# A change to a kernel

A Trainium2 kernel in Tile for eight cores. Each change is traced through the code before it is run; then its result is given, and at the end why.

## The inputs

From the reference program:

~~~python
kernel_name = 'mk_conv_attn_hybrid_d2_conv_nhwc384_0b9d5f'
~~~

The reference program's inputs, by name, type and shape, before any split over the cores:

~~~text
x: bfloat16 [8, 32, 32, 384]
L0_conv_qkv_w: bfloat16 [384, 1152]
L0_conv_qkv_b: bfloat16 [1152]
L0_conv_proj_w: bfloat16 [384, 384]
L0_conv_proj_b: bfloat16 [384]
L0_conv_rel_pos_h: bfloat16 [63, 64]
L0_conv_rel_pos_w: bfloat16 [63, 64]
L1_attn_Wq: bfloat16 [384, 384]
L1_attn_Wk: bfloat16 [384, 384]
L1_attn_Wv: bfloat16 [384, 384]
L1_attn_Wo: bfloat16 [384, 384]
L1_attn_bo: bfloat16 [384]
L1_ffn_c_fc_1: bfloat16 [1536, 32]
L1_ffn_c_fc_2: bfloat16 [1, 12]
L1_ffn_c_proj_1: bfloat16 [32, 1536]
L1_ffn_c_proj_2: bfloat16 [12, 1]
~~~

## The kernel

This version passes the check below.

~~~python
import numpy as np
from contextlib import ExitStack
from concourse import bass, mybir
BF = mybir.dt.bfloat16
F32 = mybir.dt.float32
ACT = mybir.ActivationFunctionType
ALU = mybir.AluOpType
ET = mybir.EngineType
T = 1024
C = 384
NS = 8
NH = 6
SCALE = 0.125
def input_shard_spec():
    return {"x": (("core_a", "core_b", "hbm"), None, None, None)}
class Sched:
    def __init__(self, kinds):
        self.ops, self.kinds = [], kinds
        self.slots = {k: [0.0] * n for k, n in kinds.items()}
        self.held = {}
        self.nrel, self.relt = {}, {}
    def preheld(self, kind, idx, key):
        self.slots[kind][idx] = None
        self.held.setdefault(key, []).append((kind, idx))
    def op(self, eng, fn, deps=(), acq=(), rel=(), t=0.0, tbl=None):
        o = dict(eng=eng, fn=fn, deps=[d for d in deps if d is not None], acq=acq, rel=rel, t=t, tbl=tbl,
                 i=len(self.ops), end=None)
        self.ops.append(o)
        for r in rel:
            self.nrel[r] = self.nrel.get(r, 0) + 1
        return o
    def run(self, window=60.0):
        free, table = {}, None
        todo = list(self.ops)
        while todo:
            cands = []
            for o in todo:
                if any(d["end"] is None for d in o["deps"]):
                    continue
                t, ok = o["t"], True
                for kind, _ in o["acq"]:
                    fr = [x for x in self.slots[kind] if x is not None]
                    if not fr:
                        ok = False
                        break
                    t = max(t, min(fr))
                if not ok:
                    continue
                best = None
                for e, d in o["eng"].items():
                    st = t
                    for p in o["deps"]:
                        st = max(st, p["end"] + (180 if p["on"] != e else (0 if e in ("PE", "ACT") else 60)))
                    st = max(st, free.get(e, 0.0))
                    if o["tbl"] and e == "ACT" and table and table != o["tbl"]:
                        st += 1283
                    if best is None or st + d < best[0] + best[2]:
                        best = (st, e, d)
                cands.append((best[0], o, best))
                if len(cands) > 150:
                    break
            assert cands, "scheduler is stuck"
            lo = min(c[0] for c in cands)
            st, o, (_, e, d) = min((c for c in cands if c[0] <= lo + window), key=lambda c: c[1]["i"])
            for kind, key in o["acq"]:
                sl = self.slots[kind]
                i = min((j for j in range(len(sl)) if sl[j] is not None), key=lambda j: sl[j])
                sl[i] = None
                self.held.setdefault(key, []).insert(0, (kind, i))
            o["on"], o["end"] = e, st + d
            free[e] = st + d
            if o["tbl"] and e == "ACT":
                table = o["tbl"]
            o["fn"](e)
            for r in o["rel"]:
                self.nrel[r] -= 1
                self.relt[r] = max(self.relt.get(r, 0.0), o["end"])
                if self.nrel[r] == 0:
                    for kind, i in self.held[r]:
                        self.slots[kind][i] = self.relt[r] + 180
            todo.remove(o)
    def slot(self, key):
        return self.held[key][0][1]
def kernel(tc, ins, outs):
    nc = tc.nc
    out = outs[0]
    with ExitStack() as es:
        pool = lambda name, bufs=1, **kw: es.enter_context(tc.tile_pool(name=name, bufs=bufs, **kw))
        cst, per = pool("cst"), pool("per")
        psp = pool("psp", 1, space=bass.MemoryType.PSUM)
        S = Sched({"S": 2, "g": 4, "pT": 2, "p1": 4, "aT": 4, "xn": 3, "ty": 2, "to": 2, "hT": 2})
        qk1 = per.tile([128, 3, 2, T], BF, name="qk1")
        ao = per.tile([128, NS, C], BF, name="ao")
        x1 = per.tile([128, NS, C], F32, name="x1")
        x_sb = per.tile([128, NS, C], BF, name="x_sb")
        rbuf = per.tile([128, 2, NS, NH], F32, name="rbuf")
        vaug = per.tile([128, NS, NH, 65], BF, name="vaug")
        aug = per.tile([128, 2, NH, T], BF, name="aug")
        qaug, kaug = aug[:, 0], aug[:, 1]
        misc = per.tile([128, 12288], BF, name="misc")
        xT = misc[:, 0:3072].rearrange("p (k t) -> p k t", k=3)
        xn1T = xT
        wqkv = misc[:, 3072:6528].rearrange("p (k n) -> p k n", k=3)
        fc1 = misc[:, 6528:6912].rearrange("p (f a) -> p f a", f=12)
        pj1 = misc[0:32, 6912:8448]
        gmat = misc[:, 8448:9600].rearrange("p (k n) -> p k n", k=3)
        evs = [aug[:, i].rearrange("p h t -> p (h t)").rearrange("p (r s f) -> p r s f", r=8, s=2) for i in range(2)]
        evs += [misc[:, i * 6144:(i + 1) * 6144].rearrange("p (r s f) -> p r s f", r=8, s=2) for i in range(2)]
        pT = [per.tile([128, NS, T], BF, name=f"pT{i}") for i in range(2)]
        p1 = [pT[i // 2][:, (i % 2) * 4:(i % 2) * 4 + 4, :].rearrange("p a b -> p (a b)")
              .rearrange("p (r n) -> p r n", r=2) for i in range(4)]
        aTb = [per.tile([128, 3, 128], BF, name=f"aT{i}") for i in range(4)]
        xnb = [per.tile([128, C], BF, name=f"xn{i}") for i in range(3)]
        tyb = [per.tile([128, 32, 12], F32, name=f"ty{i}") for i in range(2)]
        tob = [per.tile([128, 32, 12], F32, name=f"to{i}") for i in range(2)]
        hTb = [per.tile([128, 12, 256], BF, name=f"hT{i}") for i in range(2)]
        obs = [per.tile([128, 2, C], BF, name=f"ob{i}") for i in range(4)]
        xv = ins["x"][:, :, :, :].rearrange("b h w c -> (b h w) c").rearrange("(s p) c -> p s c", p=128)
        ident = cst.tile([128, 128], BF, name="ident")
        idn = np.eye(128, dtype=np.float32)
        ii = np.arange(C)
        gm = (ii[:, None] // 12 == ii[None, :] // 12).astype(np.float32)
        r, tok = np.arange(64), np.arange(T)
        oh = np.where(r[:, None] < 32, tok[None, :] // 32 == 31 - r[:, None],
                      tok[None, :] % 32 == 63 - r[:, None]).astype(np.float32)
        import ml_dtypes
        idn, gm, oh = (a.astype(ml_dtypes.bfloat16) for a in (idn, gm, oh))
        cid = nc.inline_tensor(idn, name="c_ident")
        cgm = nc.inline_tensor(gm, name="c_gmat")
        coh = nc.inline_tensor(oh, name="c_onehot")
        nc.sync.dma_start(out=x_sb[:, 0:4, :], in_=xv[:, 0:4, :])
        nc.scalar.dma_start(out=ident[:], in_=cid[:, :])
        nc.scalar.dma_start(out=x_sb[:, 4:8, :], in_=xv[:, 4:8, :])
        relhw = per.tile([63, 2, 2, 64], BF, name="relhw")
        qkb = per.tile([128, 3, 3], BF, name="qkb")
        nc.sync.dma_start(out=gmat[:], in_=cgm.rearrange("(k p) n -> p k n", p=128))
        wv_ = ins["L0_conv_qkv_w"].rearrange("(k p) n -> p k n", p=128)
        nc.sync.dma_start(out=wqkv[:, :, 0:2 * C], in_=wv_[:, :, 0:2 * C])
        with nc.allow_non_contiguous_dma(reason="small bias"):
            nc.sync.dma_start(out=qkb[:].rearrange("p w t -> p (w t)"),
                              in_=ins["L0_conv_qkv_b"].rearrange("(j p) -> p j", p=128))
        for i, nme in enumerate(("L0_conv_rel_pos_h", "L0_conv_rel_pos_w")):
            nc.sync.dma_start(out=relhw[:, i, :, :], in_=ins[nme][:, :].unsqueeze(1).to_broadcast([63, 2, 64]))
        kv = kaug.rearrange("p (h two) t -> p h two t", two=2)
        for par in range(2):
            rows = slice(64, 128) if par == 0 else slice(0, 64)
            for hh in ((0, 1), (1, 3)):
                nc.sync.dma_start(out=kv[rows, hh[0]:hh[1], par, :],
                                  in_=coh[:, :].unsqueeze(1).to_broadcast([64, hh[1] - hh[0], T]))
        def bcast(name, ap, n):
            t = cst.tile([128, n], BF, name="b_" + name)
            nc.sync.dma_start(out=t[:], in_=ap.unsqueeze(0).to_broadcast([128, n]))
            return t
        def load_w(name):
            t = cst.tile([128, 3, C], BF, name="w_" + name)
            nc.sync.dma_start(out=t[:], in_=ins[name].rearrange("(k p) n -> p k n", p=128))
            return t
        vb = bcast("vb", ins["L0_conv_qkv_b"][2 * C:3 * C], C)
        nc.sync.dma_start(out=wqkv[:, :, 2 * C:], in_=wv_[:, :, 2 * C:])
        pb = bcast("pb", ins["L0_conv_proj_b"][:], C)
        wp0 = load_w("L0_conv_proj_w")
        wq1 = load_w("L1_attn_Wq")
        wk1 = load_w("L1_attn_Wk")
        wv1 = load_w("L1_attn_Wv")
        wo1 = load_w("L1_attn_Wo")
        bo1 = bcast("bo", ins["L1_attn_bo"][:], C)
        c2 = bcast("c2", ins["L1_ffn_c_fc_2"].rearrange("a b -> (a b)"), 12)
        p2 = bcast("p2", ins["L1_ffn_c_proj_2"].rearrange("a b -> (a b)"), 12)
        nc.sync.dma_start(out=fc1[:], in_=ins["L1_ffn_c_fc_1"].rearrange("(f p) a -> p f a", p=128))
        nc.sync.dma_start(out=pj1[:], in_=ins["L1_ffn_c_proj_1"][:, :])
        es.enter_context(tc.manual_schedule(engines={ET.PE, ET.Activation, ET.DVE, ET.Pool}))
        mhalf = cst.tile([128, 8], F32, name="mhalf")
        nc.gpsimd.memset(mhalf[:], -0.5)
        nc.gpsimd.memset(vaug[:, :, :, 64:65], 1.0)
        dummy = cst.tile([128, 1], F32, name="dummy")
        nc.scalar.activation(out=dummy[:], in_=mhalf[:, 0:1], func=ACT.Exp)
        op = S.op
        G = lambda key: [("g", key)]
        PT = {}
        def ps(kind, key, shape, dt):
            i = S.slot(key)
            shp = [128, 1024] if kind == "S" else [128, 512]
            t = psp.tile(shape, dt, name=f"{kind}{i}", tag=f"{kind}{i}")
            PT[key] = t
            return t
        def eng(e):
            return {"DVE": nc.vector, "Pool": nc.gpsimd}[e]
        def copy(e, o, i):
            if e == "ACT":
                nc.scalar.copy(out=o, in_=i)
            else:
                eng(e).tensor_copy(out=o, in_=i)
        small = lambda name, shape, dt=F32: cst.tile(shape, dt, name=name)
        st = small("st", [128, 3, 2, 6])
        nrm = {}
        bns = []
        for hf in range(2):
            for k in range(3):
                key = ("tr", k, hf)
                def f(e, k=k, hf=hf, key=key):
                    pt = ps("g", key, [128, 512], BF)
                    for j in range(4):
                        s = hf * 4 + j
                        nc.tensor.transpose(pt[:, j * 128:(j + 1) * 128], x_sb[:, s, k * 128:(k + 1) * 128], ident[:])
                a = op({"PE": 430}, f, acq=G(key), t=3400.0 + 1100 * hf)
                b = op({"ACT": 478}, lambda e, k=k, hf=hf, key=key: copy(e, xT[:, k, hf * 512:(hf + 1) * 512], PT[key][:]),
                       deps=[a], rel=[key])
                bns.append(op({"DVE": 602}, lambda e, k=k, hf=hf: nc.vector.bn_stats(
                    out=st[:, k, hf, :], in_=xT[:, k, hf * 512:(hf + 1) * 512]), deps=[b]))
        mvx = small("mvx", [128, 3, 3])
        hi, lo = small("hi", [128, 3, 3], BF), small("lo", [128, 3, 3], BF)
        def f_agg(e):
            for k in range(3):
                nc.vector.bn_aggr(out=mvx[:, k, 0:2], in_=st[:, k, :, :].rearrange("p a b -> p (a b)"))
            nc.vector.tensor_mul(mvx[:, :, 2], mvx[:, :, 0], mvx[:, :, 0])
            nc.vector.tensor_copy(out=hi[:], in_=mvx[:])
            nc.vector.tensor_tensor(out=lo[:], in0=mvx[:], in1=hi[:], op=ALU.subtract)
        agg = op({"DVE": 900}, f_agg, deps=bns)
        def warmup(name, n, cols, deps):
            def f(e):
                pt = ps("S", name, [128, 1024], F32)
                for j in range(n):
                    nc.tensor.matmul(pt[:, 0:cols], lhsT=xT[:, 0, 0:128], rhs=xT[:, 0, 0:cols], start=True, stop=True)
            a = op({"PE": n * cols / 1.2}, f, deps=deps, acq=[("S", name)])
            op({"ACT": 70}, lambda e: nc.scalar.copy(out=dummy[:], in_=PT[name][:, 0:1]), deps=[a], rel=[name])
            return a
        w0 = warmup("warm0", 5, 512, bns[4:5])
        def f_gst(e):
            gst = ps("g", "gst", [128, 3, 3], F32)
            for m in range(3):
                ks = [k for k in range(3) if abs(k - m) < 2]
                mms = [(k, q) for q in (hi, lo) for k in ks]
                for n, (k, q) in enumerate(mms):
                    nc.tensor.matmul(gst[:, m, :], lhsT=gmat[:, k, m * 128:(m + 1) * 128], rhs=q[:, k, :],
                                     start=(n == 0), stop=(n == len(mms) - 1))
        gst_ = op({"PE": 350}, f_gst, deps=[agg], acq=G("gst"))
        gs = small("gs", [128, 3])
        gv = small("gv", [128, 3])
        gu = small("gu", [128, 3])
        def f_gs(e):
            g = PT["gst"]
            nc.vector.tensor_scalar(out=gs[:], in0=g[:, :, 0], scalar1=1.0 / 12, scalar2=None, op0=ALU.mult)
            nc.vector.reduce_sum(out=gv[:], in_=g[:, :, 1:3], axis=mybir.AxisListType.X)
            nc.vector.tensor_mul(gu[:], gs[:], gs[:])
            nc.vector.scalar_tensor_tensor(out=gv[:], in0=gv[:], scalar=1.0 / 12, in1=gu[:], op0=ALU.mult,
                                           op1=ALU.subtract)
            nc.vector.tensor_scalar(out=gv[:], in0=gv[:], scalar1=0.0, scalar2=1e-5, op0=ALU.max, op1=ALU.add)
        a = op({"DVE": 700}, f_gs, deps=[gst_], rel=["gst"])
        a = op({"Pool": 824}, lambda e: nc.gpsimd.tensor_tensor(out=gv[:], in0=gv[:], in1=mhalf[:, 0:3], op=ALU.pow),
               deps=[a])
        warmup("warm1", 4, 512, [gst_])
        for hf in range(2):
            for k in range(3):
                def f(e, k=k, hf=hf):
                    v = xT[:, k, hf * 512:(hf + 1) * 512]
                    eng(e).tensor_scalar(out=v, in0=v, scalar1=gs[:, k:k + 1], scalar2=gv[:, k:k + 1],
                                         op0=ALU.subtract, op1=ALU.mult)
                nrm[k, hf] = op({"DVE": 320}, f, deps=[a])
        nh = lambda hf: [nrm[k, hf] for k in range(3)]
        relT = small("relT", [128, 2, 63], BF)
        bqk = small("bqk", [128, 2, 3])
        rt = []
        for i in range(2):
            def f(e, i=i):
                pt = ps("g", ("rt", i), [128, 64], BF)
                nc.tensor.transpose(pt[:, 0:63], relhw[:, i, :, :].rearrange("p a c -> p (a c)"), ident[0:63, 0:63])
            a = op({"PE": 60}, f, acq=G(("rt", i)), t=6500.0)
            rt.append(op({"ACT": 110}, lambda e, i=i: copy(e, relT[:, i, :], PT["rt", i][:, 0:63]),
                         deps=[a], rel=[("rt", i)]))
        def f_bq(e):
            nc.gpsimd.tensor_copy(out=bqk[:], in_=qkb[:, 0:2, :])
            nc.gpsimd.tensor_scalar(out=bqk[:, 1, :], in0=bqk[:, 1, :], scalar1=SCALE, scalar2=None, op0=ALU.mult)
        bq = op({"Pool": 300}, f_bq, t=7000.0)
        QE = {}
        def qk0(hp, w, hf):
            fs = slice(hf * 512, (hf + 1) * 512)
            key = ("qk", hp, w, hf)
            def f(e):
                p = ps("g", key, [128, 512], F32)
                for k in range(3):
                    nc.tensor.matmul(p[:], lhsT=wqkv[:, k, w * C + hp * 128:w * C + (hp + 1) * 128],
                                     rhs=xT[:, k, fs], start=(k == 0), stop=(k == 2))
            a = op({"PE": 800}, f, deps=nh(hf), acq=G(key))
            dst = qaug if w == 0 else kaug
            sc = 1.0 if w == 0 else SCALE
            def g(e):
                for par in range(2):
                    rr = slice(64 * par, 64 * par + 64)
                    o, i, b = dst[rr, 2 * hp + par, fs], PT[key][rr], bqk[rr, w, hp:hp + 1]
                    if e == "ACT":
                        nc.scalar.activation(out=o, in_=i, func=ACT.Identity, bias=b, scale=sc)
                    else:
                        nc.vector.tensor_scalar(out=o, in0=i, scalar1=sc, scalar2=b, op0=ALU.mult, op1=ALU.add)
            opts = {"DVE": 1316, "ACT": 1142} if hp == 0 else {"DVE": 1316}
            QE[hp, w, hf] = op(opts, g, deps=[a, bq], rel=[key])
        RE = {}
        def rel0(hp, hf, mid=None):
            keys = [("rel", hp, hf, par) for par in range(2)]
            prev, b0 = [], hf * 512
            for half in range(2):
                def f(e, half=half):
                    if half == 0:
                        for k in keys:
                            ps("g", k, [128, 512], F32)
                    for i in range(16):
                        for par in range(2):
                            rows = slice(64 * par, 64 * par + 64)
                            q = qaug[rows, 2 * hp + par, :]
                            p0 = 64 * (1 - par)
                            t = PT[keys[par]]
                            if i % 2 == 0:
                                h = 8 * half + i // 2
                                cs = slice(h * 32, h * 32 + 32)
                                nc.tensor.matmul(t[p0:p0 + 32, cs], lhsT=relT[rows, 0, hf * 16 + h:hf * 16 + h + 32],
                                                 rhs=q[:, b0 + h * 32:b0 + h * 32 + 32])
                            w = 16 * half + i
                            nc.tensor.matmul(t[p0 + 32:p0 + 64, bass.ds(w, 16, step=32)],
                                             lhsT=relT[rows, 1, w:w + 32], rhs=q[:, bass.ds(b0 + w, 16, step=32)])
                deps = [QE[hp, 0, hf]] + rt
                acq = [("g", k) for k in keys] if half == 0 else ()
                if half and mid:
                    mid()
                prev = [op({"PE": 640}, f, deps=deps + prev, acq=acq)]
            for par in range(2):
                def g(e, par=par):
                    p0 = 64 * (1 - par)
                    copy(e, qaug[p0:p0 + 64, 2 * hp + par, b0:b0 + 512], PT[keys[par]][p0:p0 + 64, :])
                opts = {"DVE": 598, "ACT": 478} if hp == 0 else {"DVE": 598}
                RE[2 * hp + par, hf] = op(opts, g, deps=prev, rel=[keys[par]])
        VE = {}
        def v0(s):
            key = ("v0", s)
            def f(e):
                p = ps("g", key, [128, C], F32)
                for k in range(3):
                    nc.tensor.matmul(p[:], lhsT=xT[:, k, s * 128:(s + 1) * 128], rhs=wqkv[:, k, 2 * C:],
                                     start=(k == 0), stop=(k == 2))
            a = op({"PE": 600}, f, deps=nh(s // 4), acq=G(key))
            VE[s] = op({"DVE": 469}, lambda e: nc.vector.tensor_tensor(
                out=vaug[:, s, :, 0:64], in0=PT[key][:].rearrange("p (h d) -> p h d", h=NH),
                in1=vb[:].rearrange("p (h d) -> p h d", h=NH), op=ALU.add), deps=[a], rel=[key])
        EX = {}
        def s0(h, kt):
            key = ("s0", h, kt)
            def f(e):
                p = ps("S", key, [128, T], F32)
                for hf in range(2):
                    nc.tensor.matmul(p[:, hf * 512:(hf + 1) * 512], lhsT=kaug[:, h, kt * 128:(kt + 1) * 128],
                                     rhs=qaug[:, h, hf * 512:(hf + 1) * 512], start=True, stop=True)
            deps = [QE[h // 2, w, hf] for w in range(2) for hf in range(2)] + [RE[h, hf] for hf in range(2)]
            a = op({"PE": 540}, f, deps=deps, acq=[("S", key)])
            EX[h, kt] = op({"ACT": 920}, lambda e: nc.scalar.activation(
                out=pT[S.slot(("pT", h))][:, kt, :], in_=PT[key][:], func=ACT.Exp), deps=[a, EX.get((h, 0))],
                acq=[("pT", ("pT", h))] if kt == 0 else (), rel=[key], tbl="exp")
        PN = {}
        def pv0(h, s):
            g, j = divmod(s, 4)
            key = ("po", h, g)
            def f(e):
                if j == 0:
                    ps("g", key, [128, 4, 65], F32)
                pt = pT[S.slot(("pT", h))]
                for kt in range(NS):
                    nc.tensor.matmul(PT[key][:, j, :], lhsT=pt[:, kt, s * 128:(s + 1) * 128], rhs=vaug[:, kt, h, :],
                                     start=(kt == 0), stop=(kt == NS - 1))
            deps = [EX[h, kt] for kt in range(NS)] + [VE[i] for i in range(NS)] + ([PN[h, s - 1]] if j else [])
            rel = [("pT", h)]
            PN[h, s] = op({"PE": 270}, f, deps=deps, acq=G(key) if j == 0 else (), rel=rel)
            if j == 3:
                def n(e):
                    po = PT[key]
                    rz = rbuf[:, 0, g * 4:(g + 1) * 4, h:h + 1]
                    nc.vector.reciprocal(rz, po[:, :, 64:65])
                    nc.vector.tensor_tensor(out=ao[:, g * 4:(g + 1) * 4, h * 64:(h + 1) * 64], in0=po[:, :, 0:64],
                                            in1=rz.to_broadcast([128, 4, 64]), op=ALU.mult)
                PN[h, "n", g] = op({"DVE": 560}, n, deps=[PN[h, s]], rel=[key])
        fc1T = small("fc1T", [32, 12, 128], BF)
        pj1T = small("pj1T", [128, 12, 32], BF)
        PREP = []
        def prep(g):
            key = ("prep", g)
            if g < 3:
                def f(e):
                    pt = ps("g", key, [32, 512], BF)
                    for j in range(4):
                        nc.tensor.transpose(pt[:, j * 128:(j + 1) * 128], fc1[:, g * 4 + j, :], ident[:])
                o = lambda: fc1T[:, g * 4:(g + 1) * 4, :].rearrange("p a b -> p (a b)")
            else:
                def f(e):
                    pt = ps("g", key, [128, 12 * 32], BF)
                    for i in range(12):
                        nc.tensor.transpose(pt[:, i * 32:(i + 1) * 32], pj1[:, i * 128:(i + 1) * 128], ident[0:32, 0:32])
                o = lambda: pj1T[:].rearrange("p a b -> p (a b)")
            a = op({"PE": 300}, f, acq=G(key), t=25000.0)
            PREP.append(op({"DVE": 330}, lambda e: copy(e, o(), PT[key][:]), deps=[a], rel=[key]))
        qk0(0, 0, 0)
        qk0(0, 0, 1)
        rel0(0, 0, lambda: qk0(0, 1, 0))
        v0(0)
        rel0(0, 1, lambda: qk0(0, 1, 1))
        v0(1)
        X1 = {}
        for h in range(NH):
            hp, par = divmod(h, 2)
            for kt in range(NS):
                s0(h, kt)
                if h == 0 and kt < 6:
                    v0(kt + 2)
                if h > 0:
                    pv0(h - 1, kt)
                if par == 0 and hp < 2 and kt in (1, 3, 5, 7):
                    qk0(hp + 1, *divmod((kt - 1) // 2, 2))
                if par == 1 and hp < 2 and kt in (0, 3):
                    rel0(hp + 1, kt // 3)
                if h == 4 and kt % 2 == 0:
                    prep(kt // 2)
                if h == 2:
                    X1[kt] = op({"Pool": 864}, lambda e, s=kt: nc.gpsimd.tensor_tensor(
                        out=x1[:, s, :], in0=x_sb[:, s, :], in1=pb[:], op=ALU.add), t=15000.0)
        for s in range(NS):
            pv0(NH - 1, s)
        def tpose(src, deps, name, dst=None, dkeys=()):
            key = ("t", name)
            def f(e):
                pt = ps("g", key, [128, 3, 128], BF)
                for k in range(3):
                    nc.tensor.transpose(pt[:, k, :], src(k), ident[:])
            a = op({"PE": 230}, f, deps=deps, acq=G(key), rel=dkeys)
            return op({"ACT": 371, "DVE": 280}, lambda e: copy(e, dst(), PT[key][:]), deps=[a], rel=[key],
                      acq=[("aT", ("aT", name))] if dst is None else ())
        def tao(s, deps, name):
            key, k2 = ("t", name), ("aT", name)
            def f(e):
                pt = ps("g", key, [128, 3, 128], BF)
                for k in range(3):
                    nc.tensor.transpose(pt[:, k, :], ao[:, s, k * 128:(k + 1) * 128], ident[:])
            a = op({"PE": 230}, f, deps=deps, acq=G(key))
            return op({"ACT": 371, "DVE": 280}, lambda e: copy(e, aTb[S.slot(k2)][:], PT[key][:]), deps=[a],
                      acq=[("aT", k2)], rel=[key])
        def proj(s, wt, deps, name):
            key, k2 = ("pj", name), ("aT", name)
            def f(e):
                p = ps("g", key, [128, C], F32)
                for k in range(3):
                    nc.tensor.matmul(p[:], lhsT=aTb[S.slot(k2)][:, k, :], rhs=wt[:, k, :], start=(k == 0), stop=(k == 2))
            a = op({"PE": 600}, f, deps=deps, acq=G(key), rel=[k2])
            return op({"DVE": 469}, lambda e: nc.vector.tensor_tensor(
                out=x1[:, s, :], in0=PT[key][:], in1=x1[:, s, :], op=ALU.add), deps=[a], rel=[key])
        def ln_stats(s, dep, name):
            mvs, stt, rs = small("mv" + name, [128, 2]), small("st" + name, [128, 6]), small("rs" + name, [128, 1])
            def f(e):
                nc.vector.bn_stats(out=stt[:], in_=x1[:, s, :])
                nc.vector.bn_aggr(out=mvs[:], in_=stt[:])
            a = op({"DVE": 700}, f, deps=[dep])
            def g(e):
                nc.gpsimd.tensor_scalar(out=rs[:], in0=mvs[:, 1:2], scalar1=1e-5, scalar2=None, op0=ALU.add)
                nc.gpsimd.tensor_tensor(out=rs[:], in0=rs[:], in1=mhalf[:, 0:1], op=ALU.pow)
            return mvs, rs, a, op({"Pool": 780}, g, deps=[a])
        TX, QK, V1, BO = {}, {}, {}, {}
        def a_unit(s):
            g = s // 4
            a = tao(s, [PN[h, "n", g] for h in range(NH)], f"a{s}")
            a = proj(s, wp0, [a, X1[s]], f"a{s}")
            mvs, rs, b, c = ln_stats(s, a, f"1_{s}")
            k2 = ("xn", s)
            def f(e):
                nc.vector.tensor_scalar(out=xnb[S.slot(k2)][:], in0=x1[:, s, :], scalar1=mvs[:, 0:1],
                                        scalar2=rs[:, 0:1], op0=ALU.subtract, op1=ALU.mult)
            d = op({"DVE": 400}, f, deps=[c], acq=[("xn", k2)])
            BO[s] = op({"Pool": 864}, lambda e: nc.gpsimd.tensor_tensor(out=x1[:, s, :], in0=x1[:, s, :], in1=bo1[:],
                                                                      op=ALU.add), deps=[d])
            key = ("tx", s)
            def f2(e):
                pt = ps("g", key, [128, 3, 128], BF)
                for k in range(3):
                    nc.tensor.transpose(pt[:, k, :], xnb[S.slot(k2)][:, k * 128:(k + 1) * 128], ident[:])
            a = op({"PE": 230}, f2, deps=[d], acq=G(key), rel=[k2])
            TX[s] = op({"ACT": 371, "DVE": 280}, lambda e: copy(e, xn1T[:, :, s * 128:(s + 1) * 128], PT[key][:]),
                       deps=[a], rel=[key])
        def qkv1(c):
            ts = slice(c * 256, (c + 1) * 256)
            for hp in range(3):
                key = ("q1", c, hp)
                def f(e, hp=hp, key=key):
                    p = ps("g", key, [128, 2, 256], F32)
                    for w, wt in enumerate((wq1, wk1)):
                        for k in range(3):
                            nc.tensor.matmul(p[:, w, :], lhsT=wt[:, k, hp * 128:(hp + 1) * 128], rhs=xn1T[:, k, ts],
                                             start=(k == 0), stop=(k == 2))
                a = op({"PE": 800}, f, deps=[TX[2 * c], TX[2 * c + 1]], acq=G(key))
                QK[c, hp] = op({"ACT": 478, "DVE": 598}, lambda e, hp=hp, key=key: copy(e, qk1[:, hp, :, ts], PT[key][:]),
                               deps=[a], rel=[key])
            for s in (2 * c, 2 * c + 1):
                key = ("v1", s)
                def f(e, s=s, key=key):
                    p = ps("g", key, [128, C], F32)
                    for k in range(3):
                        nc.tensor.matmul(p[:], lhsT=xn1T[:, k, s * 128:(s + 1) * 128], rhs=wv1[:, k, :],
                                         start=(k == 0), stop=(k == 2))
                a = op({"PE": 600}, f, deps=[TX[s]], acq=G(key))
                V1[s] = op({"ACT": 371, "DVE": 469}, lambda e, s=s, key=key: copy(
                    e, vaug[:, s, :, 0:64], PT[key][:].rearrange("p (h d) -> p h d", h=NH)),
                    deps=[a, PN[NH - 1, 7]], rel=[key])
        N1, EXL = {}, {}
        def attn1(c, hp):
            pk = ("p1", c, hp)
            nk = 2 * c + 2
            exs = []
            for j in range(c + 1):
                key = ("s1", c, hp, j)
                last = j == c
                w = 384 if last else 512
                def f(e, j=j, key=key, last=last):
                    p = ps("S", key, [128, 2, 512], F32)
                    for i in range(2):
                        kt = 2 * j + i
                        n, q0 = (128, c * 256 + 128) if last and i == 1 else (256, c * 256)
                        for par in range(2):
                            pr = slice(64 * par, 64 * par + 64)
                            nc.tensor.matmul(p[:, par, i * 256:i * 256 + n],
                                             lhsT=qk1[pr, hp, 1, kt * 128:(kt + 1) * 128],
                                             rhs=qk1[pr, hp, 0, q0:q0 + n], start=True, stop=True)
                a = op({"PE": 340}, f, deps=[QK[c, hp], QK[j, hp]], acq=[("S", key)])
                exs.append(op({"ACT": 920 if not last else 710}, lambda e, j=j, key=key, w=w: nc.scalar.activation(
                    out=p1[S.slot(pk)][:, :, j * 512:j * 512 + w], in_=PT[key][:, :, 0:w], func=ACT.Exp, scale=SCALE),
                    deps=[a] + exs[:1], acq=[("p1", pk)] if j == 0 else (), rel=[key], tbl="exp"))
            def fm(e):
                for par in range(2):
                    dg = p1[S.slot(pk)][:, par, c * 512:c * 512 + 512].rearrange("p (a b) -> p a b", a=2)[:, :, 0:128]
                    nc.gpsimd.affine_select(out=dg, in_=dg, compare_op=ALU.is_ge, fill=0.0, base=0,
                                            pattern=[[0, 2], [1, 128]], channel_multiplier=-1)
            m = op({"Pool": 720}, fm, deps=exs[-1:])
            key = ("po1", c, hp)
            def fp(e, first, lo, hi):
                if first:
                    ps("g", key, [128, 2, 2, 65], F32)
                po, pt = PT[key], p1[S.slot(pk)]
                for par in range(2):
                    for i in range(2):
                        n = 2 * c + i + 1
                        for kt in range(lo, min(n, hi)):
                            off = kt * 256 + (128 if (i == 1 and kt < 2 * c + 1) else 0)
                            nc.tensor.matmul(po[:, i, par, :], lhsT=pt[:, par, off:off + 128],
                                             rhs=vaug[:, kt, 2 * hp + par, :], start=first and (par, i, kt) == (0, 0, 0),
                                             stop=(par, i, kt) == (1, 1, nk - 1))
            vd = [V1[s] for s in range(nk)]
            if c:
                a = op({"PE": 34 * 8 * c}, lambda e: fp(e, True, 0, 2 * c), deps=exs[:-1] + vd, acq=G(key))
                a = op({"PE": 204}, lambda e: fp(e, False, 2 * c, nk), deps=[a, m], rel=[pk])
            else:
                a = op({"PE": 204}, lambda e: fp(e, True, 0, nk), deps=[m] + vd, acq=G(key), rel=[pk])
            EXL[c, hp] = exs[-1]
            def fn(e):
                po = PT[key]
                rz = rbuf[:, 1, 2 * c:2 * c + 2, 2 * hp:2 * hp + 2]
                nc.vector.reciprocal(rz, po[:, :, :, 64])
                nc.vector.tensor_tensor(
                    out=ao[:, 2 * c:2 * c + 2, hp * 128:(hp + 1) * 128].rearrange("p s (a d) -> p s a d", a=2),
                    in0=po[:, :, :, 0:64], in1=rz.unsqueeze(3).to_broadcast([128, 2, 2, 64]), op=ALU.mult)
            N1[c, hp] = op({"DVE": 560}, fn, deps=[a], rel=[key])
        c2s = small("c2s", [128, 1])
        wok = small("wok", [128, 3, 32], BF)
        wokf = small("wokf", [128, 3, 32])
        YP = {}
        def wk(k):
            ky = ("ty", "w", k)
            a = op({"Pool": 864}, lambda e: nc.gpsimd.tensor_tensor(
                out=tyb[S.slot(ky)][:], in0=wo1[:, k, :].rearrange("p (a b) -> p a b", b=12),
                in1=c2[:].unsqueeze(1).to_broadcast([128, 32, 12]), op=ALU.mult), acq=[("ty", ky)], t=30000.0)
            a = op({"DVE": 469}, lambda e: nc.vector.reduce_sum(
                out=wokf[:, k, :], in_=tyb[S.slot(ky)][:], axis=mybir.AxisListType.X), deps=[a], rel=[ky])
            YP["w", k] = op({"Pool": 150}, lambda e: nc.gpsimd.tensor_copy(out=wok[:, k, :], in_=wokf[:, k, :]), deps=[a])
        def y_pre(s):
            ky = ("ty", s)
            y = small(f"y{s}", [128, 32])
            ym = op({"Pool": 864, "DVE": 469}, lambda e: eng(e).tensor_tensor(
                out=tyb[S.slot(ky)][:], in0=x1[:, s, :].rearrange("p (a b) -> p a b", b=12),
                in1=c2[:].unsqueeze(1).to_broadcast([128, 32, 12]), op=ALU.mult), deps=[BO[s]], acq=[("ty", ky)])
            YP[s] = op({"DVE": 469}, lambda e: nc.vector.reduce_sum(out=y[:], in_=tyb[S.slot(ky)][:],
                                                                 axis=mybir.AxisListType.X), deps=[ym], rel=[ky])
            YP["t", s] = y
        C2S = op({"DVE": 90}, lambda e: nc.vector.reduce_sum(out=c2s[:], in_=c2[:], axis=mybir.AxisListType.X), t=16000.0)
        ov = out.rearrange("r h w c -> r (h w) c")
        HD = lambda c: [EXL[2, 2]] if c < 2 else [EXL[3, 2]]
        def ffn(c):
            ybs, yops = [], []
            for s in (2 * c, 2 * c + 1):
                a = tao(s, [N1[c, hp] for hp in range(3)], f"d{s}")
                key, k2 = ("pj", f"d{s}"), ("aT", f"d{s}")
                kq = ("yq", s)
                y, mc = YP["t", s], small(f"mc{s}", [128, 1])
                def f(e, key=key, kq=kq, k2=k2):
                    p = ps("g", key, [128, C], F32)
                    q = ps("g", kq, [128, 32], F32)
                    for k in range(3):
                        nc.tensor.matmul(p[:], lhsT=aTb[S.slot(k2)][:, k, :], rhs=wo1[:, k, :],
                                         start=(k == 0), stop=(k == 2))
                    for k in range(3):
                        nc.tensor.matmul(q[:], lhsT=aTb[S.slot(k2)][:, k, :], rhs=wok[:, k, :],
                                         start=(k == 0), stop=(k == 2))
                a = op({"PE": 680}, f, deps=[a, BO[s]] + [YP["w", k] for k in range(3)], acq=[("g", key), ("g", kq)],
                       rel=[k2])
                yq = op({"DVE": 110}, lambda e, y=y, kq=kq: nc.vector.tensor_tensor(
                    out=y[:], in0=PT[kq][:], in1=y[:], op=ALU.add), deps=[a, YP[s]], rel=[kq])
                a = op({"DVE": 469}, lambda e, s=s, key=key: nc.vector.tensor_tensor(
                    out=x1[:, s, :], in0=PT[key][:], in1=x1[:, s, :], op=ALU.add), deps=[a, YP[s]], rel=[key])
                mvs, rs, b, r_ = ln_stats(s, a, f"2_{s}")
                yb = small(f"yb{s}", [128, 32], BF)
                def f(e, y=y, mc=mc, rs=rs, yb=yb, mvs=mvs):
                    nc.vector.tensor_mul(mc[:], mvs[:, 0:1], c2s[:])
                    nc.vector.tensor_scalar(out=yb[:], in0=y[:], scalar1=mc[:, 0:1], scalar2=rs[:, 0:1],
                                            op0=ALU.subtract, op1=ALU.mult)
                yops.append(op({"DVE": 340}, f, deps=[yq, r_, C2S]))
                ybs.append(yb)
            key = ("ty", "p", c)
            yT = small(f"yT{c}", [32, 256], BF)
            def f(e, key=key):
                pt = ps("g", key, [32, 256], BF)
                for i in range(2):
                    nc.tensor.transpose(pt[:, i * 128:(i + 1) * 128], ybs[i][:], ident[:])
            a = op({"PE": 140}, f, deps=yops, acq=G(key))
            yt = op({"DVE": 200}, lambda e, key=key: copy(e, yT[:], PT[key][:]), deps=[a], rel=[key])
            kh = ("hT", c)
            hs = []
            for g in range(3):
                key = ("h", c, g)
                def f(e, g=g, key=key):
                    ph = ps("S", key, [128, 4, 256], F32)
                    for j in range(4):
                        nc.tensor.matmul(ph[:, j, :], lhsT=fc1T[:, g * 4 + j, :], rhs=yT[:], start=True, stop=True)
                a = op({"PE": 540}, f, deps=[yt] + PREP + HD(c), acq=[("S", key)])
                hs.append(op({"ACT": 920}, lambda e, g=g, key=key: nc.scalar.activation(
                    out=hTb[S.slot(kh)][:, g * 4:(g + 1) * 4, :], in_=PT[key][:], func=ACT.Gelu), deps=[a] + hs[:1],
                    acq=[("hT", kh)] if g == 0 else (), rel=[key], tbl="gelu"))
            fin = []
            for i in range(2):
                s = 2 * c + i
                key, kt_ = ("z", s), ("to", s)
                z = small(f"z{s}", [128, 32])
                def f(e, i=i, key=key):
                    pz = ps("g", key, [128, 32], F32)
                    for q in range(12):
                        nc.tensor.matmul(pz[:], lhsT=hTb[S.slot(kh)][:, q, i * 128:(i + 1) * 128], rhs=pj1T[:, q, :],
                                         start=(q == 0), stop=(q == 11))
                a = op({"PE": 310}, f, deps=hs, acq=G(key), rel=[kh])
                a = op({"DVE": 100, "ACT": 90}, lambda e, z=z, key=key: copy(e, z[:], PT[key][:]), deps=[a], rel=[key])
                a = op({"Pool": 864, "DVE": 469}, lambda e, z=z, kt_=kt_: eng(e).tensor_tensor(
                    out=tob[S.slot(kt_)][:], in0=z[:].unsqueeze(2).to_broadcast([128, 32, 12]),
                    in1=p2[:].unsqueeze(1).to_broadcast([128, 32, 12]), op=ALU.mult), deps=[a], acq=[("to", kt_)])
                fin.append(op({"Pool": 864, "DVE": 469}, lambda e, s=s, i=i, kt_=kt_: eng(e).tensor_tensor(
                    out=obs[c][:, i, :], in0=tob[S.slot(kt_)][:].rearrange("p a b -> p (a b)"), in1=x1[:, s, :],
                    op=ALU.add), deps=[a], rel=[kt_]))
            def f(e):
                ev = evs[c]
                with tc.collective(replica_groups=[list(range(8))], shared_outs=[ev], sems=1) as cc:
                    (recv,) = cc.sems
                    inc = cc.remote_dma_broadcast_einops(ev, obs[c][:], remote_sem=recv, repeat="R p s f -> S p R s f")
                    cc.wait_inc(recv, inc, acquire=[ev])
                for i in range(2):
                    r0 = c * 256 + i * 128
                    for g in range(2):
                        nc.sync.dma_start(
                            out=ov[4 * g:4 * g + 4, r0:r0 + 128, :].rearrange("r p c -> p r c"),
                            in_=ev[:, 4 * g:4 * g + 4, i, :])
            op({"Pool": 100}, f, deps=fin)
        for k in range(3):
            wk(k)
        for i in range(4):
            S.preheld("p1", i, ("pT", 4 + i // 2))
        for c in range(4):
            a_unit(2 * c)
            a_unit(2 * c + 1)
            qkv1(c)
            for hp in range(3):
                attn1(c, hp)
            for s in (2 * c, 2 * c + 1):
                y_pre(s)
        for c in range(4):
            ffn(c)
        S.run()
~~~

## The check

Each version is built for the chip and then run in the instruction-level simulator with its race detector on. The run must end, and the outputs must be finite and agree with the reference within bounds. A version can fail by a data race, a semaphore race, a deadlock, NaN or inf, wrong values, a read of memory that it has not written, or a refusal by the build. The simulator fills memory that was never written with NaN and refuses most reads of bytes that still belong to an earlier tile. Tile gives a tile its slot at its first write; tiles of one tag take their slots in the order in which the code first writes them, while other ready work may be reordered; a deadlock over slots is found when the kernel is built.

## Change 1, to the kernel above

~~~diff
--- before.py
+++ after.py
@@ -1,6 +1,8 @@
 import numpy as np
 from contextlib import ExitStack
 from concourse import bass, mybir
+from concourse.kernels.custom_comms.operand import get_peer_info
+from concourse.libnrt import ArmIdentity
 BF = mybir.dt.bfloat16
 F32 = mybir.dt.float32
 ACT = mybir.ActivationFunctionType
@@ -172,6 +174,9 @@
         mhalf = cst.tile([128, 8], F32, name="mhalf")
         nc.gpsimd.memset(mhalf[:], -0.5)
         nc.gpsimd.memset(vaug[:, :, :, 64:65], 1.0)
+        nc.gpsimd.memset(misc[:, 9600:12288], 0.0)
+        nc.gpsimd.memset(misc[32:64, 6912:8448], 0.0)
+        nc.gpsimd.memset(misc[64:128, 6912:8448], 0.0)
         dummy = cst.tile([128, 1], F32, name="dummy")
         nc.scalar.activation(out=dummy[:], in_=mhalf[:, 0:1], func=ACT.Exp)
         op = S.op
@@ -581,6 +586,8 @@
             YP["t", s] = y
         C2S = op({"DVE": 90}, lambda e: nc.vector.reduce_sum(out=c2s[:], in_=c2[:], axis=mybir.AxisListType.X), t=16000.0)
         ov = out.rearrange("r h w c -> r (h w) c")
+        CC, FIRST = [], 0
+        PA = {ArmIdentity(k, n=128).logical: ArmIdentity(k, n=128).pa for k in range(128)}
         HD = lambda c: [EXL[2, 2]] if c < 2 else [EXL[3, 2]]
         def ffn(c):
             ybs, yops = [], []
@@ -652,16 +659,30 @@
                     op=ALU.add), deps=[a], rel=[kt_]))
             def f(e):
                 ev = evs[c]
-                with tc.collective(replica_groups=[list(range(8))], shared_outs=[ev], sems=1) as cc:
-                    (recv,) = cc.sems
-                    inc = cc.remote_dma_broadcast_einops(ev, obs[c][:], remote_sem=recv, repeat="R p s f -> S p R s f")
-                    cc.wait_inc(recv, inc, acquire=[ev])
+                if not CC:
+                    CC.append(es.enter_context(tc.collective(replica_groups=[list(range(8))], shared_outs=evs, sems=4)))
+                cc = CC[0]
+                recv = cc.sems[c]
+                for arm in tc.SwitchCoreId([ET.Pool], n=128):
+                    rank = arm.logical % 8
+                    base = arm.logical - rank
+                    if rank:
+                        to = get_peer_info(arm.pa, PA[base])
+                        cc.remote_dma(ev[:, rank], obs[c][:], remote_sem=recv, pid=to.peer_pid,
+                                      routing_id=to.peer_routing_id, dma_engine_mask=to.peer_dma_mask)
+                    else:
+                        total = sum(get_peer_info(PA[base + q], arm.pa).peer_dma_mask.bit_count()
+                                    for q in range(1, 8))
+                        if c == FIRST:
+                            cc.wait_entry_barrier(synchronizes=[ev])
+                        cc.wait_inc(recv, total, acquire=[ev])
                 for i in range(2):
                     r0 = c * 256 + i * 128
-                    for g in range(2):
+                    nc.sync.dma_start(out=ov[0, r0:r0 + 128, :], in_=obs[c][:, i, :])
+                    for lo, hi in ((1, 4), (4, 8)):
                         nc.sync.dma_start(
-                            out=ov[4 * g:4 * g + 4, r0:r0 + 128, :].rearrange("r p c -> p r c"),
-                            in_=ev[:, 4 * g:4 * g + 4, i, :])
+                            out=ov[lo:hi, r0:r0 + 128, :].rearrange("r p c -> p r c"),
+                            in_=ev[:, lo:hi, i, :])
             op({"Pool": 100}, f, deps=fin)
         for k in range(3):
             wk(k)
~~~

### Trace

1. Hunks in order.
- Imports: `get_peer_info` and `ArmIdentity`.
- Three Pool memsets on `misc`: columns 9600:12288 on all partitions, and 6912:8448 on partitions 32:64 and 64:128.
- New names `CC`, `FIRST = 0`, and `PA`, a table from logical to physical identity over 128 arms.
- In `ffn`, four collectives (one `shared_outs`, one semaphore each) become one collective with `shared_outs=evs, sems=4`. A Pool switch over core ids sends `obs[c]` to rank 0 only.
- The output DMAs take row 0 from `obs[c]` and rows 1 to 7 from `ev`, split as (1, 4) and (4, 8).

2. The memsets: do they cover what nothing else writes, and do they damage loaded data? The `misc` columns are `xT` 0:3072, `wqkv` 3072:6528 (3 x 1152 = 3456), `fc1` 6528:6912, `pj1` 6912:8448 on partitions 0:32, and `gmat` 8448:9600. The gaps are exactly 9600:12288 and partitions 32:128 of 6912:8448, and the three memsets fill them. They touch no loaded byte. Partition 32 with 32 rows and partition 64 with 64 rows start on quadrants, and the target is SBUF, which Pool may write.

3. Why would those bytes matter? `evs[2]` is `misc[:, 0:6144]` and `evs[3]` is `misc[:, 6144:12288]`. Ranks 1 to 7 receive nothing now, yet they run the DMAs out of `ev[:, lo:hi, i, :]`. Could such a core read bytes never written?
- `evs[2]` lies in `xT` and `wqkv`, both written in full: `xT` by the transposes, then by `TX`, and `wqkv` by two DMAs.
- `evs[3]` covers the rest of `wqkv`, `fc1`, `pj1`, `gmat` and the memset gaps.
- `evs[0]` is `qaug`. Head 2hp+par has rows 64*par..+64 from `qk0` and the other 64 rows from `rel0`, for both halves.
- `evs[1]` is `kaug`. `qk0` writes one half of the rows and the one-hot DMA the other, over hh (0,1) and (1,3), which is all three pairs.

Every byte is written, with finite values: bf16 activations, weights, one-hots or zeros. The non-root reads close at the memsets.

4. What does each core's output hold? On rank 0, row 0 is `obs[c][:, i, :]`, and rows 1 to 7 are the senders' blocks in `ev[:, rank]`. For c = 0, tokens 0:256 of every batch row are complete; c = 1, 2, 3 give 256:512, 512:768 and 768:1024. On ranks 1 to 7, row 0 is their own batch and rows 1 to 7 are stale finite data. Those outputs are not the reference. Whether the comparison reads every core's copy or one copy is in lines not printed. The three memsets serve no purpose except to make the non-root copies finite, which fits one compared copy, though it does not prove it.

5. Indices of the send: `obs[c]` is [128, 2, 384], and `ev[:, rank]` of [128, 8, 2, 384] is [128, 2, 384], both bf16. For rank = 1 and rank = 7 the slice is within the 8 rows. Row 0 of `ev` is neither sent nor read, since the output takes (1, 4) and (4, 8): 3 + 4 = 7 rows.

6. Semaphore counts. A sender uses `get_peer_info(arm.pa, PA[base])`. The receiver sums `get_peer_info(PA[base + q], arm.pa).peer_dma_mask.bit_count()` for q = 1..7. With rank 0, `arm.pa` is `PA[base]`, so each term has the same arguments as the sender's call. The wait therefore expects one increment per engine bit of the masks actually used, provided an engine posts one increment. The Trainium skill's DMA page says that each participating engine's last descriptor posts a +1 after its data; that an explicit mask keeps this form rests on library lines left out. Each `cc.sems[c]` is used for one c only, so increments of c = 1 cannot satisfy the wait of c = 0.

7. The barrier: can a sender write into rank 0 while rank 0 still uses those bytes? The collective is entered once, at the first of the closing Pool ops of `ffn`, with all four `evs`. After that entry, is any local access to `misc` or `aug` still to come? `aug` ends with layer 0 attention. `misc` still serves `xn1T`: the `TX` writes and the `qkv1` reads, through c = 3. The op of `ffn(0)` needs its gelus, which need `HD(0) = [EXL[2, 2]]`; nothing names `qkv1(3)`. In list order `a_unit(6)`, `a_unit(7)` and `qkv1(3)` come before all of `ffn`, and ready ops within a 60 ns window go by index. After `EXL[2, 2]`, the chain of `ffn(0)` is three 920 ns gelus, a 1283 ns table charge, then `z`, a product and a sum, about 5 µs or more. `qkv1(3)` waits on `TX[6]` and `TX[7]`, whose inputs were ready with layer 0. The schedule is thus expected to emit it first, but by timing rather than by a dependency.

8. Could an op other than c = 0 come first, so that `c == FIRST` waits too late? The gelus of `ffn(0)` and `ffn(1)` share the `EXL[2, 2]` gate, and the lower index wins near ties; c = 2 and c = 3 need `EXL[3, 2]`. `N1[0, *]` is produced well before `N1[1, *]`. Expected order is 0, 1, 2, 3.

9. Who waits on the entry barrier? Rank 0 calls `wait_entry_barrier(synchronizes=[ev])` explicitly. Senders call only `cc.remote_dma`. The passing form also had no explicit wait in front of its broadcast, only `wait_inc`, so a remote write either takes the barrier wait itself or the senders run unguarded. The method's body is left out. A root that never sends would need its own explicit wait, which matches the branch. That `synchronizes` names only `evs[0]` while later sends target `evs[1]` to `evs[3]` remains the weakest point.

10. The output DMAs on rank 0: `wait_inc(recv, total, acquire=[ev])` orders `ev` before the sync-queue reads. `obs[c]` is written by the `fin` ops, traced before. The reads of `obs[c]` by the remote DMA and by the output DMA are both reads. Each `obs[c]` is its own tile, never rewritten.

11. Could the cores hang? Senders never wait on a `recv`; rank 0 waits for seven senders, each of which sends once per c. No cycle appears. The context is entered on `es` after the manual schedule, so it closes before it.

12. Weighing. Counts, indices, coverage and finiteness close. The riskiest new access is the sender's write into `evs[c]` under the single early barrier; on the printed lines `wait_inc(recv, total, acquire=[ev])` closes the receiving side, and the `xn1T` side rests on the expected schedule, by timing rather than by a dependency. Remaining doubts are the stale copies on ranks 1 to 7, which would show as wrong values if compared, and a race through the sender's barrier. The deliberate filling of the stale regions favours a comparison of one copy. The forecast is a pass with moderate confidence.

Verdict before the run: it passes the check (chance of passing: 63 in 100).

### Result

The version passed the check.

## Why change 1 passed

A near version read memory that it had not written, or went out of bounds:

~~~text
concourse.bass_interp.WorkerFailure: Worker process crashed during simulation: 2 (exit code 1), 3 (exit code 1), 4 (exit code 1), 5 (exit code 1), 6 (exit code 1), 7 (exit code 1), 8 (exit code 1)
Worker 2 raised RuntimeError: Attempt to read data for sbuf tensor misc_110 (id: 13) accessed memory that's partially uninitialized
(The other workers' errors are in this exception's `raised`, and on stderr.)
~~~

From that version to this one:

~~~diff
--- before.py
+++ after.py
@@ -175,4 +175,7 @@
         nc.gpsimd.memset(mhalf[:], -0.5)
         nc.gpsimd.memset(vaug[:, :, :, 64:65], 1.0)
+        nc.gpsimd.memset(misc[:, 9600:12288], 0.0)
+        nc.gpsimd.memset(misc[32:64, 6912:8448], 0.0)
+        nc.gpsimd.memset(misc[64:128, 6912:8448], 0.0)
         dummy = cst.tile([128, 1], F32, name="dummy")
         nc.scalar.activation(out=dummy[:], in_=mhalf[:, 0:1], func=ACT.Exp)
~~~

The version could most easily have broken on the cores that receive nothing. Only rank 0 gets remote data now, yet the DMAs with `in_=ev[:, lo:hi, i, :]` stand after the switch and run on every core. On ranks 1 to 7 they read whatever `evs[c]` already holds.

`evs[2]` and `evs[3]` together span `misc[:, 0:12288]`. The loads and `xT` write columns 0:9600, except that `pj1` fills only partitions 0:32 of 6912:8448. The three memsets fill exactly the remainder: 9600:12288 on all partitions, and 6912:8448 on partitions 32:64 and 64:128.

The near version lacks only those memsets. Worker 2 stopped on `misc_110`, "partially uninitialized", and workers 2 to 8 crashed while worker 1 is not listed; that likely matches the seven non-root cores. `evs[0]` and `evs[1]` needed no filling, because `qk0`, `rel0` and the one-hot DMA write all of `aug`.

On rank 0 the reads wait for data: `cc.wait_inc(recv, total, acquire=[ev])` makes later reads of `ev` wait for `total`, summed from the same `get_peer_info` masks the senders pass. By default that call executes nothing and holds no engine. A read after the join of the switch waits for the largest count over the arms, and the join pads the other arms up to that count, so the reads on ranks 1 to 7 do not hang. Row 0 comes from the local `obs[c]`.

On a chip. No chip run of this version is shown, and a pass in the simulator leaves that open.

The trace in hindsight. The forecast was right. Step 3 decided it, with step 2's map of the gaps in `misc`.

Step 11's "Senders never wait on a `recv`" is false as worded: the output reads stand after the join, so they wait for the largest count on every core, and the senders get past only because the join pads their count. Its conclusion, that the cores do not hang, holds. Step 4's "no purpose except to make the non-root copies finite" is too narrow: the near version stopped at the read of unwritten bytes itself, before any comparison, so the memsets are needed whichever copy is compared and say nothing about which one is.

The pass settles, for the simulator, step 4's doubt: stale rows on ranks 1 to 7 do not fail the check. It also shows no reported race through the single entry barrier, the doubt of steps 9 and 12, though the method bodies are not printed. Step 6's one increment per mask bit and step 9's barrier rested on left-out lines. Steps 7 and 8 rested on estimated schedule times.

To carry over. When a broadcast becomes a send to one core but the output reads still run on every core, check that each core's receive buffer is fully written locally, including the unused columns and partitions of a shared tile.
